# A change to a kernel

A Trainium2 kernel in raw Bass. Each change is traced through the code before it is run; then its result is given, and at the end why.

## The inputs

The reference program's inputs, by name, type and shape:

~~~text
x: float32 [16, 128, 512]
ctx_2048: float32 [16, 128, 512]
L0_attn_gamma: float32 [512]
L0_attn_Wq: float32 [512, 2048]
L0_attn_Wkv: float32 [512, 256]
L0_attn_Wo: float32 [2048, 512]
L0_xattn_w_in: float32 [384, 128]
L0_xattn_b_in: float32 [384]
L0_xattn_w_out: float32 [128, 128]
L0_xattn_b_out: float32 [128]
L0_xattn_w_ct: float32 [128, 128]
L0_xattn_b_ct: float32 [128]
L0_ffn_gate_w: float32 [2816, 512]
L0_ffn_down_w: float32 [512, 1408]
L0_ffn_gate_norm_w: float32 [512]
L0_ffn_down_norm_w: float32 [1408]
~~~

## The kernel

This version passes the check below. Parts that the changes do not touch are left out, as marked.

~~~python
import numpy as np
from contextlib import ExitStack
import concourse.bass as bass
from concourse import mybir
F32 = mybir.dt.float32
F32R = mybir.dt.float32r
BF16 = mybir.dt.bfloat16
ALU = mybir.AluOpType
ACT = mybir.ActivationFunctionType
AX = mybir.AxisListType
P = 128
B = 16
D = 512
KD = D // P
EPS = 1e-5
BIG = 1e30
H = 16
DH = 128
NG = 2
G = B // NG
HG = 4
U = H // HG
F = 1408
KF = F // P
def done(i, per, n, start=0):
    return i * per + n + 1 + start
def free(i, per, n):
    return i * per + n + 1
NQ = H * DH
PIECES = [(0, i * F, (i + 1) * F) for i in range(2 * KD)] + [(1, a * D, min(a + 3, KF) * D) for a in range(0, KF, 3)]
# ... lines 31 to 34 left out
def load_piece(sp, dram, n, to):
    i, lo, hi = PIECES[n]
    if i == 0:
        k, at = divmod(lo, 2 * F)
        return sp.dma_start(to[:, 0:hi - lo], dram["gateT"][k * P:(k + 1) * P, at:at + hi - lo])
    src = dram["downT"][lo // D * P:hi // D * P, :].rearrange("(k p) n -> p k n", p=P)
    return sp.dma_start(to[:, 0:hi - lo].rearrange("p (k n) -> p k n", n=D), src)
def norm_scales(nc, t, again, ctx):
    pool_done = ctx.enter_context(nc.semaphore("pool_done"))
    dve_done = ctx.enter_context(nc.semaphore("dve_done"))
    mv_done = ctx.enter_context(nc.semaphore("mv_done"))
    mean, var = t["mv"][:, :, 0], t["mv"][:, :, 1]
    half = t["half"][:, 0:1].to_broadcast([P, B])
    def gpsimd_part(pool):
        pool.wait_ge(dve_done, 1)
        pool.tensor_tensor(t["r1"][:, :], t["ve"][:, :], half, ALU.pow).then_inc(pool_done, 1)
        if again:
            pool.wait_ge(dve_done, 4)
            pool.tensor_tensor(t["r2"][:, :], t["ve"][:, :], half, ALU.pow).then_inc(pool_done, 1)
    def vector_part(dve, meanwhile=(lambda: None, lambda: None)):
# ... lines 55 to 57 left out
        dve.tensor_scalar(t["ve"][:, :], var, EPS, None, ALU.add).then_inc(dve_done, 1)
        meanwhile[0]()
        dve.wait_ge(pool_done, 1)
        if again:
            dve.tensor_tensor(t["r2"][:, :], t["r1"][:, :], t["r1"][:, :], ALU.mult).then_inc(dve_done, 1)
            dve.wait_ge(dve_done, 2)
            dve.tensor_tensor(t["r3"][:, :], t["r2"][:, :], var, ALU.mult).then_inc(dve_done, 1)
            dve.wait_ge(dve_done, 3)
            dve.tensor_scalar(t["ve"][:, :], t["r3"][:, :], EPS, None, ALU.add).then_inc(dve_done, 1)
            meanwhile[1]()
            dve.wait_ge(pool_done, 2)
            dve.tensor_tensor(t["scale"][:, :], t["r1"][:, :], t["r2"][:, :], ALU.mult).then_inc(dve_done, 1)
            dve.wait_ge(dve_done, 5)
        else:
            dve.tensor_copy(t["scale"][:, :], t["r1"][:, :]).then_inc(dve_done, 1)
            dve.wait_ge(dve_done, 2)
# ... lines 74 to 156 stand in the diff
    PAIRS = H // 2
# ... lines 158 to 163 stand in the diff
            return ctx.enter_context(nc.sbuf_tensor(f"a_{name}", shape, dt))
        def sem(name):
            return ctx.enter_context(nc.semaphore(f"a_{name}"))
        def bank(name):
            return ctx.enter_context(nc.psum_tensor(name, [P, 512], F32))
# ... lines 169 to 171 left out
        Yb = [bank(f"Yb{i}") for i in range(2)]
        xh = sb("xh", [P, NG, D], F32)
        xTh = sb("xTh", [P, KD, TK], F32R)
        xTl = sb("xTl", [P, KD, TK], F32R)
# ... lines 176 to 182 left out
        turned = sb("turned", [P, 512], F32)
        rmax = sb("rmax", [P, 16], F32)
# ... lines 185 to 196 stand in the diff
        xT_hi, v_hi = sem("xT_hi"), sem("v_hi")
        rot_parts, rot_ready, qh_ready, ql_ready = sem("rot_parts"), sem("rot_ready"), sem("qh_ready"), sem("ql_ready")
        s_full, s_shifted = sem("s_full"), sem("s_shifted")
        rmax_ready, mparts_ready, negm_ready = sem("rmax_ready"), sem("mparts_ready"), sem("negm_ready")
# ... lines 201 to 207 stand in the diff
            return not isinstance(g, int) or 0 <= g < G
        def before(g, s, k):
            return (g, s - k) if s >= k else (g - 1, s - k + STEPS)
# ... lines 211 to 221 left out
        def pairs_at(g, par, s):
            own = [(g, par, s + 3)] if s + 3 < PAIRS else []
# ... lines 224 to 232 stand in the diff
        def rbuf(par, r):
            return rot[(par * ROTS + r) % 2]
# ... lines 235 to 242 left out
        @block.tensor
        def _(pe):
            pe.sem_inc(s_shifted, SH0)
# ... lines 246 to 251 stand in the diff
                    for k in range(KD):
                        mm = pe.transpose(qbank(par, j)[:, k * P:(k + 1) * P], xh[:, j, k * P:(k + 1) * P], t["ident"][:, :])
                    mm.then_inc(q_full, 1)
            def project(out, w_hi, w_lo):
                for k in range(KD):
                    pe.matmul(out, w_hi(k), xTh[:, k, :], start=(k == 0), stop=False)
                    pe.matmul(out, w_hi(k), xTl[:, k, :], start=False, stop=False)
# ... lines 259 to 285 stand in the diff
                cols = slice(j * P, (j + 1) * P)
                pe.matmul(out, t["ident_b"][:, :], t["causal"][:, None, :].to_broadcast([P, HG, P]),
                          start=True, stop=False)
                pe.matmul(out, kh[par][:, cols], qh[u % 2][:, :, cols], start=False, stop=False)
# ... lines 290 to 295 stand in the diff
            def values(g, par, s):
                cols = slice(s % NG * P, (s % NG + 1) * P)
                pe.wait_ge(pl_ready, done(g, STEPS, s))
                pe.wait_ge(oN_ready, free(g, STEPS, s))
                pe.wait_ge(rl_ready, free(g, STEPS, s))
                pe.matmul(Lb[:, :], t["onesR"][:, :], ph[:, :], start=True, stop=False)
                pe.matmul(Lb[:, :], t["onesR"][:, :], pl[:, :], start=False, stop=True)
                pe.matmul(Ob[:, :], vh[par][:, cols], ph[:, :], start=True, stop=False)
                pe.matmul(Ob[:, :], vh[par][:, cols], pl[:, :], start=False, stop=False)
# ... lines 305 to 315 stand in the diff
                if real(pg):
                    shift(pg, ps)
# ... lines 318 to 323 left out
                late = s == STEPS - 3
                if real(pg) and not late:
# ... lines 326 to 333 stand in the diff
                if s == STEPS - 3 and real(g + 1):
                    keys_values(g + 1, 1 - par)
            groups(pe, step)
        @block.scalar
        def _(act):
# ... lines 339 to 344 stand in the diff
                act.activation(pr[:, :], Sb[s % 2][:, :], ACT.Exp, scale=DH ** -0.5).then_inc(pr_ready, 1)
                act.wait_ge(pr_ready, done(g, STEPS, s, PR0))
                act.activation(ph[:, :], pr[:, :], ACT.Copy).then_inc(ph_ready, 1)
            def reciprocals(g, s):
# ... lines 349 to 351 left out
                act.wait_ge(oN_ready, free(g, STEPS, s))
                act.activation(rl[:, :], Lb[:, :], ACT.Exp, scale=-1.0).then_inc(rl_ready, 1)
            def rotated_high(g, par, r):
                act.wait_ge(rot_ready, done(g, ROTS, r))
# ... lines 356 to 361 stand in the diff
                    for j in range(NG):
                        act.wait_ge(q_full, done(g + 1, USES, j))
                        act.activation(xTh[:, :, j * P:(j + 1) * P],
                                       qbank(1 - par, j)[:, :].rearrange("p (k c) -> p k c", k=KD), ACT.Copy).then_inc(xT_hi, 1)
                if s == STEPS - 2 and real(g + 1):
                    act.wait_ge(rot_parts, done(g + 1, 2 * ROTS + 1, 2))
                    act.activation(vh[1 - par][:, :], qbank(1 - par, KV)[:, TK:2 * TK], ACT.Copy).then_inc(v_hi, 1)
# ... lines 369 to 376 stand in the diff
                    act.activation(w_stage[:, 0:hi - lo], w_stage[:, 0:hi - lo], ACT.Abs,
                                   accum_out=t["w_part"][:, n:n + 1]).then_inc(w_summed, 1)
# ... lines 379 to 401 stand in the diff
                    pool.tensor_tensor(
                        Dg[0:32, :].rearrange("p (c i) -> p c i", i=32),
                        t["ident"][0:32, None, 0:32].to_broadcast([32, 16, 32]),
# ... lines 405 to 412 stand in the diff
            dve.sem_inc(q_free, QF0)
# ... lines 414 to 419 stand in the diff
                bank = qbank(par, n)
# ... lines 421 to 425 left out
                def product(dst, lo, hi, to, table, signal=rot_parts):
                    dve.tensor_tensor(dst[to:to + hi - lo, 0:width].rearrange("p (j c) -> p j c", c=P),
                                      bank[lo:hi, 0:width].rearrange("p (j c) -> p j c", c=P),
                                      t[table][lo:hi, None, :].to_broadcast([hi - lo, tokens, P]),
                                      ALU.mult).then_inc(signal, 1)
# ... lines 431 to 449 left out
            def normalise(g, s):
                dve.wait_ge(rl_ready, done(g, STEPS, s, RL0))
                dve.wait_ge(y_full, free(g, STEPS, s))
                dve.tensor_tensor(oN[:, s % 2, :], Ob[:, :], rl[:, :], ALU.mult).then_inc(oN_ready, 1)
            def add_to_x(g, s):
                dve.wait_ge(y_full, done(g, STEPS, s, Y0))
                if s >= NG:
                    dve.wait_ge(x_new, done(g, STEPS, s - NG, X0))
                xb = t["X"][:, bass.ds(g * NG + s % NG, 1), :].rearrange("p a d -> p (a d)")
                dve.tensor_tensor(xb, xb, Yb[s % 2][:, :], ALU.add).then_inc(x_new, 1)
            def statistics(group):
                dve.wait_ge(x_new, done(group, STEPS, STEPS - 1, X0))
# ... lines 462 to 468 stand in the diff
                if s == STEPS - 2 and real(g + 1):
                    dve.wait_ge(v_hi, done(g + 1, 1, 0))
                    dve.tensor_tensor(vl[1 - par][:, :], qbank(1 - par, KV)[:, TK:2 * TK], vh[1 - par][:, :].bitcast(F32),
                                      ALU.subtract).then_inc(q_free, 1)
# ... lines 473 to 499 stand in the diff
BAND = 64
TS = 64
NT = D // TS
PAIRS = XH // 2
WIN = 3 * TS
# ... lines 505 to 517 left out
def setup_cross(nc, t, dram):
    with ExitStack() as ctx:
        w_in = ctx.enter_context(nc.semaphore("w_in"))
        folded = ctx.enter_context(nc.semaphore("folded"))
        norm_gpsimd, norm_vector = norm_scales(nc, t, False, ctx)
# ... lines 523 to 525 left out
        block = ctx.enter_context(nc.Block())
# ... lines 527 to 530 left out
        def _(act):
            act.dma_start(band[:, :], dram["band"]).then_inc(band_in, 16)
            act.wait_ge(band_in, 16)
            act.activation(t["band"][:, :], band[:, :], ACT.Copy)
        @block.sync
        def _(sp):
            for name in names:
                sp.dma_start(t[name][:, :], dram[name]).then_inc(w_in, 16)
            sp.wait_ge(w_in, 16 * len(names))
        @block.tensor
        def _(pe):
            pe.wait_ge(w_in, 16 * len(names))
            pe.matmul(bv_out[:, 0:1], t["wout"][:, :], t["bv"][:, :], start=True, stop=True)
            pe.wait_ge(w_sized, 2)
            pe.matmul(bv_out[:, 2:4], t["ones"][:, :], w_size[:, :], start=True, stop=True).then_inc(folded, 1)
        @block.gpsimd
        def _(pool):
            norm_gpsimd(pool)
        @block.vector
        def _(dve):
            for i, first, last in ((0, 0, GATES), (1, GATES, len(PIECES))):
                dve.tensor_reduce(w_size[:, i:i + 1], t["w_part"][:, first:last], AX.X, ALU.add).then_inc(w_sized, 1)
            norm_vector(dve, (lambda: dve.memset(t["Vw"][1][:, :, :], 1.0),))
            dve.memset(t["Vw"][0][:, :, :], 1.0)
            dve.memset(t["mx"][:, :, :], 0.0)
            dve.wait_ge(w_in, 16 * len(names))
            dve.wait_ge(folded, 1)
            dve.tensor_tensor(t["bo"][:, :], bv_out[:, 0:1], t["bout"][:, :], ALU.add)
            for i in range(2):
                dve.tensor_scalar(w_mean[:, i:i + 1], bv_out[:, 2 + i:3 + i], 1.0 / (P * WIDTHS[i]), EPS, ALU.mult, ALU.max).then_inc(w_meant, 1)
            dve.wait_ge(w_meant, 2)
            dve.reciprocal(t["w_inv"][:, :], w_mean[:, :])
            dve.tensor_scalar(t["wf"][:, :], w_mean[:, :], 1.0 / 127.0, None, ALU.mult)
def real(b):
    return not isinstance(b, int) or 0 <= b < B
def cross(nc, t, dram):
    with ExitStack() as ctx:
        def sb(name, shape, dt):
            return ctx.enter_context(nc.sbuf_tensor(f"x_{name}", shape, dt))
        def sem(name):
            return ctx.enter_context(nc.semaphore(f"x_{name}"))
# ... lines 572 to 584 left out
        oN = sb("oN", [P, D], F32)
# ... lines 586 to 588 left out
        parts = {"q": nc.dram_tensor("q_parts", (3, P, D), BF16, kind="Internal").ap(),
                 "k": nc.dram_tensor("k_parts", (3, P, D), BF16, kind="Internal").ap()}
# ... lines 591 to 601 left out
        oU_scaled, oN_ready = sem("oU_scaled"), sem("oN_ready")
# ... lines 603 to 605 left out
        block = ctx.enter_context(nc.Block())
# ... lines 607 to 653 left out
            def project(b, half):
                wait(pe, x1_ready, b + 1)
                wait(pe, (q_rest, k_rest)[half], b)
                return pe.matmul(XY[:, half, :], t["wqk"][:, half * P:(half + 1) * P], x1[b % 2][:, :], start=True, stop=True)
# ... lines 658 to 776 left out
                pool.tensor_tensor(m3[half][:, 1, :], mr[half][:, :], t["ones"][0:32, 0:TS], ALU.mult).then_inc(m_mid, 1)
# ... lines 778 to 811 left out
            def keep(name, src, b, done_sem, read, runs, kept):
                wait(sp, read, runs * b)
                wait(sp, done_sem, b + 1)
                sp.dma_start(parts[name].rearrange("j p t -> p j t"), src[:, :, :]).then_inc(kept, 16)
# ... lines 816 to 849 left out
                dve.tensor_scalar(x1[b % 2][:, :], t["X"][:, b, :], t["scale"][:, b:b + 1], t["shift"][:, b:b + 1],
                                  ALU.mult, ALU.add).then_inc(x1_ready, 1)
# ... lines 852 to 903 left out
                            dve.scalar_tensor_tensor(out=t["X"][:, b - 3, :], in0=Ab[:, :], scalar=t["bct"][:, 0:1], in1=t["X"][:, b - 3, :],
                                                     op0=ALU.add, op1=ALU.add).then_inc(x_new, 1)
# ... lines 906 to 945 left out
        norm_gpsimd, norm_vector = norm_scales(nc, t, True, ctx)
        block = ctx.enter_context(nc.Block())
        @block.sync
        def _(sp):
            sp.dma_start(t["g1"][:, :], dram["g1"].rearrange("(a n) -> a n", a=1).to_broadcast([P, D])).then_inc(rows_in, 16)
            sp.dma_start(t["g2"][:, :], dram["g2"].rearrange("(a n) -> a n", a=1).to_broadcast([P, F])).then_inc(rows_in, 16)
            sp.wait_ge(rows_in, 32)
        @block.gpsimd
        def _(pool):
            norm_gpsimd(pool)
        @block.vector
        def _(dve):
            norm_vector(dve)
def ffn(nc, t, out):
    H0 = 2
    with ExitStack() as ctx:
        def sb(name, shape, dt):
            return ctx.enter_context(nc.sbuf_tensor(f"f_{name}", shape, dt))
        def sem(name):
            return ctx.enter_context(nc.semaphore(f"f_{name}"))
# ... lines 966 to 969 left out
        Yb = ctx.enter_context(nc.psum_tensor("Yf", [P, 512], F32))
# ... lines 971 to 998 left out
        y_full, x_done, out_done = sem("y_full"), sem("x_done"), sem("out_done")
        block = ctx.enter_context(nc.Block())
# ... lines 1001 to 1101 left out
                    pool.tensor_tensor(rms[:, :], hms[:, :], t["half"][:, :], ALU.pow).then_inc(rms_ready, 1)
# ... lines 1103 to 1113 left out
        def _(sp):
            with sp.Fori(0, B) as b:
                sp.wait_ge(x_done, b + 1)
                sp.dma_start(out[bass.ds(b, 1), :, :].rearrange("a t d -> t (a d)"),
                             t["X"][:, bass.ds(b, 1), :].rearrange("p a d -> p (a d)")).then_inc(out_done, 16)
            sp.wait_ge(out_done, 16 * B)
        @block.vector
        def _(dve):
# ... lines 1122 to 1127 left out
                dve.tensor_scalar(xn[:, :], row("X", b), t["scale"][:, bass.ds(b, 1)], t["shift"][:, bass.ds(b, 1)],
                                  ALU.mult, ALU.add).then_inc(xn_ready, 1)
# ... lines 1130 to 1152 left out
            def hidden(b, par, c):
                lo, hi = CHUNKS[c]
# ... lines 1155 to 1164 left out
            def hidden_maximum(b, c):
                lo, hi = CHUNKS[c]
# ... lines 1167 to 1222 left out
def program(nc, dram, out):
    with ExitStack() as ctx:
        def sb(name, shape, dt):
            return ctx.enter_context(nc.sbuf_tensor(name, shape, dt))
        t = {
            "X": sb("X", [P, B, D], F32),
            "ident": sb("ident", [P, P], F32), "ident_b": sb("ident_b", [P, P], BF16),
            "ones": sb("ones", [P, P], F32),
# ... lines 1231 to 1237 stand in the diff
        with ExitStack() as own:
            def sa(name, shape, dt):
                t[name] = own.enter_context(nc.sbuf_tensor(name, shape, dt))
            sa("cos", [P, P], F32)
            sa("onesR", [P, P], F32R)
            sa("Dg", [P, 512], F32R)
            sa("sinS", [P, P], F32)
# ... lines 1245 to 1255 stand in the diff
        t["gateQ"] = weights.enter_context(nc.sbuf_tensor("gateQ", [P, KD * 2 * F], BF16))
        t["downQ"] = weights.enter_context(nc.sbuf_tensor("downQ", [P, KF * D], BF16))
        t["wf"] = weights.enter_context(nc.sbuf_tensor("wf", [P, 2], F32))
        with ExitStack() as own:
            def sa(name, shape, dt):
                t[name] = own.enter_context(nc.sbuf_tensor(name, shape, dt))
# ... lines 1262 to 1273 left out
            t["Vw"] = [own.enter_context(nc.sbuf_tensor(f"Vw{i}", [P, NT, P], F32)) for i in range(2)]
# ... lines 1275 to 1278 left out
        with ExitStack() as own:
            def sa(name, shape, dt):
                t[name] = own.enter_context(nc.sbuf_tensor(name, shape, dt))
# ... lines 1282 to 1285 left out
def constants():
    inv = (1.0 / 10000.0 ** (np.arange(0, DH, 2, dtype=np.float32) / np.float32(DH))).astype(np.float32)
    angle = np.arange(P, dtype=np.float32)[None, :] * inv[:, None]
    cos, sin = np.cos(angle), np.sin(angle)
# ... lines 1290 to 1300 left out
def cross_layout(w_in, b_in, w_out, b_out, w_ct, b_ct):
    cols = (np.arange(XD)[:, None] + np.arange(XH)[None, :] * XD).reshape(-1)
    cols = np.concatenate([cols, P + cols])
    w_in, w_out = np.asarray(w_in), np.asarray(w_out)
    b_in, b_out, b_ct = np.asarray(b_in), np.asarray(b_out), np.asarray(b_ct)
    heads = np.array([[slot_of(p, hh) for p in range(PAIRS)] for hh in range(2)])
# ... lines 1307 to 1309 left out
    half = np.arange(P) // XD % 2
# ... lines 1311 to 1318 left out
def kernel(**inputs):
# ... lines 1320 to 1326 left out
    dram = {name[3:]: nc.dram_tensor(name, a.shape, mybir.dt.from_np(a.dtype), kind="ExternalInput").ap()
# ... lines 1328 to 1332 left out
~~~

## The check

Each version is built for the chip and then run in the instruction-level simulator with its race detector on. The run must end, and the outputs must be finite and agree with the reference within bounds. A version can fail by a data race, a semaphore race, a deadlock, NaN or inf, wrong values, a read of memory that it has not written, or a refusal by the build. The simulator fills memory that was never written with NaN and refuses most reads of bytes that still belong to an earlier tile.

## Change 1, to the kernel above

~~~diff
--- before.py
+++ after.py
@@ -74,83 +74,10 @@
         dve.scalar_tensor_tensor(out=t["shift"][:, :], in0=mean, scalar=-1.0, in1=t["scale"][:, :],
                                  op0=ALU.mult, op1=ALU.mult)
     return gpsimd_part, vector_part
-def setup_attention(nc, t, dram):
-    with ExitStack() as ctx:
-        def sem(name):
-            return ctx.enter_context(nc.semaphore(name))
-        QUARTER = B // 4
-        x_in = [sem(f"x_in{i}") for i in range(4)]
-        consts_in = sem("consts_in")
-        gamma_in = sem("gamma_in")
-        wq_in = [sem(f"wq_in{k}") for k in range(KD)]
-        wkv_in = sem("wkv_in")
-        hi_done = sem("hi_done")
-        const_set = sem("const_set")
-        stage = ctx.enter_context(nc.sbuf_tensor("stage", [P, KD * NQ], F32))
-        causal = ctx.enter_context(nc.sbuf_tensor("causal_f32", [P, P], F32))
-        wkv = ctx.enter_context(nc.sbuf_tensor("wkv", [P, KD, 2 * DH], F32))
-        stats_done = sem("stats_done")
-        norm_gpsimd, norm_vector = norm_scales(nc, t, True, ctx)
-        block = ctx.enter_context(nc.Block())
-        names = ("ident", "cos", "sinS")
-        @block.sync
-        def _(sp):
-            for i in range(4):
-                b = i * QUARTER
-                sp.dma_start(t["X"][:, b:b + QUARTER, :], dram["x"][b:b + QUARTER].rearrange("b t d -> t b d")).then_inc(x_in[i], 16)
-            for k in range(1, KD, 2):
-                sp.dma_start(stage[:, k * NQ:(k + 1) * NQ], dram["Wq"][k * P:(k + 1) * P, :]).then_inc(wq_in[k], 16)
-        @block.gpsimd
-        def _(pool):
-            with nc.allow_non_contiguous_dma(reason="512 numbers, once"):
-                pool.dma_start(t["gamma"][:, :], dram["gamma"].rearrange("(k p) -> p k", p=P)).then_inc(gamma_in, 16)
-            pool.dma_start(wkv[:, :, :], dram["Wkv"].rearrange("(k p) n -> p k n", p=P)).then_inc(wkv_in, 16)
-            for k in range(0, KD, 2):
-                pool.dma_start(stage[:, k * NQ:(k + 1) * NQ], dram["Wq"][k * P:(k + 1) * P, :]).then_inc(wq_in[k], 16)
-            for name in names:
-                pool.dma_start(t[name][:, :], dram[name]).then_inc(consts_in, 16)
-            pool.dma_start(causal[:, :], dram["causal"]).then_inc(consts_in, 16)
-            pool.memset(t["half"][:, :], -0.5).then_inc(const_set, 1)
-            pool.memset(t["Dg"][:, :].bitcast(F32), 0.0).then_inc(const_set, 1)
-            pool.wait_ge(const_set, 2)
-            norm_gpsimd(pool)
-        @block.scalar
-        def _(act):
-            act.wait_ge(gamma_in, 16)
-            act.wait_ge(wkv_in, 16)
-            for k in range(KD):
-                act.activation(t["WkvH"][:, k, :], wkv[:, k, :], ACT.Copy, scale=t["gamma"][:, k:k + 1]).then_inc(hi_done, 1)
-            for k in range(KD):
-                act.wait_ge(wq_in[k], 16)
-                act.activation(t["WqH"][:, k, :], stage[:, k * NQ:(k + 1) * NQ], ACT.Copy,
-                               scale=t["gamma"][:, k:k + 1]).then_inc(hi_done, 1)
-            act.wait_ge(consts_in, (len(names) + 1) * 16)
-            act.activation(t["ident_b"][:, :], t["ident"][:, :], ACT.Copy)
-            act.activation(t["causal"][:, :], causal[:, :], ACT.Copy)
-            act.dma_start(t["Wo"][:, :, :], dram["Wo"].rearrange("(h p) n -> p h n", p=P)).then_inc(t["wo_in"], 16)
-        @block.vector
-        def _(dve):
-            dve.memset(t["ones"][:, :], 1.0).then_inc(t["ones_set"], 1)
-            dve.wait_ge(t["ones_set"], 1)
-            dve.tensor_copy(t["onesR"][:, :], t["ones"][:, :])
-            dve.wait_ge(gamma_in, 16)
-            dve.wait_ge(wkv_in, 16)
-            for k in range(KD):
-                dve.wait_ge(hi_done, k + 1)
-                dve.scalar_tensor_tensor(out=t["WkvL"][:, k, :], in0=wkv[:, k, :], scalar=t["gamma"][:, k:k + 1],
-                                         in1=t["WkvH"][:, k, :].bitcast(F32), op0=ALU.mult, op1=ALU.subtract)
-            for b in range(B):
-                dve.wait_ge(x_in[b // QUARTER], 16)
-                dve.bn_stats(t["stats"][:, b, :], t["X"][:, b, :]).then_inc(stats_done, 1)
-            dve.wait_ge(stats_done, B)
-            def low_parts(first):
-                for k in (first, first + 1):
-                    dve.wait_ge(wq_in[k], 16)
-                    dve.wait_ge(hi_done, KD + k + 1)
-                    dve.scalar_tensor_tensor(out=t["WqL"][:, k, :], in0=stage[:, k * NQ:(k + 1) * NQ],
-                                             scalar=t["gamma"][:, k:k + 1], in1=t["WqH"][:, k, :].bitcast(F32),
-                                             op0=ALU.mult, op1=ALU.subtract)
-            norm_vector(dve, (lambda: low_parts(0), lambda: low_parts(2)))
+def plain_and_rounded(nc, ctx, name, shape):
+    with nc.sbuf_tensor(f"{name}_plain", shape, F32) as plain:
+        pass
+    return plain, ctx.enter_context(nc.sbuf_tensor(name, shape, F32R))
 def attention(nc, t, dram):
     STEPS = U * NG
     TK = NG * P
@@ -158,6 +85,8 @@
     KV = NG
     USES = NG + 1 + PAIRS
     ROTS = 1 + PAIRS
+    X_RUNS = ((0, NG), (NG, B // 2), (B // 2, B))
+    SUMMED_FIRST = len(PIECES) - STEPS
     QF0, QL0, SH0, PR0, OL0, RL0, ON0, Y0, X0, DG0 = 2, 2, 1, 2, 1, 1, 1, 2, 2, 1
     with ExitStack() as ctx:
         def sb(name, shape, dt):
@@ -185,12 +114,31 @@
         mparts = sb("mparts", [32, 4, 16], F32)
         negm = sb("negm", [32, 16], F32)
         Dg = t["Dg"]
-        pr = sb("pr", [P, 512], F32)
+        def two(name, shape):
+            return plain_and_rounded(nc, ctx, f"a_{name}", shape)
+        pr, pl = two("pr", [P, 512])
         ph = sb("ph", [P, 512], F32R)
-        pl = sb("pl", [P, 512], F32R)
         rl = sb("rl", [P, 512], F32)
-        oN = sb("oN", [P, 2, 512], F32)
+        oN, oL = two("oN", [P, 2, 512])
+        oH = sb("oH", [P, 2, 512], F32R)
+        causal = sb("causal", [P, P], F32)
         w_stage = sb("w_stage", [P, WIDEST], F32)
+        WqH, WqL, WkvH, WkvL = t["WqH"], t["WqL"], t["WkvH"], t["WkvL"]
+        Wq, Wkv = t["Wq"], t["Wkv"]
+        WoH = [sb(f"WoH{i}", [P, HG, D], F32R) for i in range(2)]
+        WoLp, WoL = zip(*(two(f"WoL{i}", [P, HG, D]) for i in range(2)))
+        wo_parts = nc.dram_tensor("wo_parts", (U, 2, P, HG * D), F32, kind="Internal").ap()
+        x_in = [sem(f"x_in{i}") for i in range(len(X_RUNS))]
+        gamma_in, consts_in, masks_in = sem("gamma_in"), sem("consts_in"), sem("masks_in")
+        wkv_in, wq_in = sem("wkv_in"), [sem(f"wq_in{c}") for c in range(U)]
+        const_set, onesR_set, masks_ready = sem("const_set"), sem("onesR_set"), sem("masks_ready")
+        kv_high, kv_low = sem("kv_high"), sem("kv_low")
+        wq0_high, wq0_low = sem("wq0_high"), sem("wq0_low")
+        wq_scaled, wq_high, wq_low = sem("wq_scaled"), sem("wq_high"), sem("wq_low")
+        stats_done, mv_done, norm_step, pow_done = sem("stats_done"), sem("mv_done"), sem("norm_step"), sem("pow_done")
+        shift_done, slot_free = sem("shift_done"), sem("slot_free")
+        wo_raw, wo_in = [sem(f"wo_raw{i}") for i in range(2)], [sem(f"wo_in{i}") for i in range(2)]
+        wo_high, wo_low, wo_kept = sem("wo_high"), sem("wo_low"), [sem(f"wo_kept{u}") for u in range(U)]
         w_in, w_summed = sem("w_in"), sem("w_summed")
         xh_ready = sem("xh_ready")
         q_full, q_free = sem("q_full"), sem("q_free")
@@ -201,7 +149,7 @@
         dg_ready = sem("dg_ready")
         pr_ready, ph_ready, pl_ready, ol_full = sem("pr_ready"), sem("ph_ready"), sem("pl_ready"), sem("ol_full")
         lnl_ready, rl_ready = sem("lnl_ready"), sem("rl_ready")
-        oN_ready = sem("oN_ready")
+        oN_ready, oH_ready, oL_ready = sem("oN_ready"), sem("oH_ready"), sem("oL_ready")
         y_full, x_new = sem("y_full"), sem("x_new")
         block = ctx.enter_context(nc.Block())
         def real(g):
@@ -224,9 +172,10 @@
             following = {STEPS - 2: [0, 1], STEPS - 1: [2]}.get(s, [])
             return [p for p in own + [(g + 1, 1 - par, m) for m in following] if real(p[0])]
         def summed_at(g, s):
-            first = len(PIECES) // 2
-            if isinstance(g, int) and g in (0, G - 1) and s < first:
-                return [s + (first if g else 0)]
+            if isinstance(g, int) and g == 0 and 3 <= s < 3 + SUMMED_FIRST:
+                return [s - 3]
+            if isinstance(g, int) and g == G - 1:
+                return [SUMMED_FIRST + s]
             return []
         def qbank(par, n):
             return Qb[(par * USES + n) % 2]
@@ -246,6 +195,8 @@
             pe.sem_inc(ol_full, OL0)
             pe.sem_inc(y_full, Y0)
             def transposes(g, par):
+                if isinstance(g, int) and g == 0:
+                    pe.wait_ge(consts_in, 16 * 3)
                 for j in range(NG):
                     pe.wait_ge(xh_ready, done(g, NG, j))
                     pe.wait_ge(q_free, free(g, USES, j))
@@ -259,27 +210,36 @@
                     mm = pe.matmul(out, w_lo(k), xTh[:, k, :], start=False, stop=(k == KD - 1))
                 return mm
             def keys_values(g, par):
+                if isinstance(g, int) and g == 0:
+                    pe.wait_ge(kv_low, KD)
                 pe.wait_ge(q_free, done(g, USES, NG - 1, QF0))
                 bank = qbank(par, KV)
-                project(bank[:, 0:TK], lambda k: t["WkvH"][:, k, 0:DH], lambda k: t["WkvL"][:, k, 0:DH])
+                project(bank[:, 0:TK], lambda k: WkvH[:, k, 0:DH], lambda k: WkvL[:, k, 0:DH])
                 for j in range(NG):
                     out = bank[:, TK + j * P:TK + (j + 1) * P]
                     cols = slice(j * P, (j + 1) * P)
                     for k in range(KD):
-                        pe.matmul(out, xTh[:, k, cols], t["WkvH"][:, k, DH:], start=(k == 0), stop=False)
-                        pe.matmul(out, xTh[:, k, cols], t["WkvL"][:, k, DH:], start=False, stop=False)
-                        mm = pe.matmul(out, xTl[:, k, cols], t["WkvH"][:, k, DH:], start=False, stop=(k == KD - 1))
+                        pe.matmul(out, xTh[:, k, cols], WkvH[:, k, DH:], start=(k == 0), stop=False)
+                        pe.matmul(out, xTh[:, k, cols], WkvL[:, k, DH:], start=False, stop=False)
+                        mm = pe.matmul(out, xTl[:, k, cols], WkvH[:, k, DH:], start=False, stop=(k == KD - 1))
                 mm.then_inc(q_full, 1)
             def project_pair(g, par, m):
                 n = NG + 1 + m
+                if isinstance(g, int) and g == 0:
+                    if m < 2:
+                        pe.wait_ge(wq0_low, KD)
+                    else:
+                        pe.wait_ge(wq_low, m - 1)
                 pe.wait_ge(q_free, free(g, USES, n))
                 for i in range(2):
                     cols = slice((2 * m + i) * DH, (2 * m + i + 1) * DH)
-                    mm = project(qbank(par, n)[:, i * TK:(i + 1) * TK], lambda k: t["WqH"][:, k, cols],
-                                 lambda k: t["WqL"][:, k, cols])
+                    mm = project(qbank(par, n)[:, i * TK:(i + 1) * TK], lambda k: WqH[:, k, cols],
+                                 lambda k: WqL[:, k, cols])
                 mm.then_inc(q_full, 1)
             def scores(g, par, s):
                 u, j = divmod(s, NG)
+                if isinstance(g, int) and (g, s) == (0, 0):
+                    pe.wait_ge(masks_ready, 2)
                 pe.wait_ge(ql_ready, done(g, ROTS, 2 * u + 2, QL0))
                 pe.wait_ge(pr_ready, free(g, STEPS, s))
                 out = Sb[s % 2][:, :]
@@ -290,6 +250,8 @@
                 pe.matmul(out, kh[par][:, cols], ql[u % 2][:, :, cols], start=False, stop=False)
                 pe.matmul(out, kl[par][:, cols], qh[u % 2][:, :, cols], start=False, stop=True).then_inc(s_full, 1)
             def shift(g, s):
+                if isinstance(g, int) and (g, s) == (0, 0):
+                    pe.wait_ge(onesR_set, 1)
                 pe.wait_ge(dg_ready, done(g, STEPS, s, DG0))
                 pe.matmul(Sb[s % 2][:, :], t["onesR"][:, :], Dg[:, :],
                           start=False, stop=True, skip_group_check=True).then_inc(s_shifted, 1)
@@ -305,11 +267,17 @@
                 pe.matmul(Ob[:, :], vl[par][:, cols], ph[:, :], start=False, stop=True).then_inc(ol_full, 1)
             def out_projection(g, s):
                 u = s // NG
-                pe.wait_ge(oN_ready, done(g, STEPS, s, ON0))
+                pe.wait_ge(oL_ready, done(g, STEPS, s))
+                if isinstance(g, int) and g == 0:
+                    pe.wait_ge(wo_low, HG * (u + 1))
+                else:
+                    pe.wait_ge(wo_in[u % 2], (g - 1) * (32 * U // 2) + 32 * (u // 2 + 1))
                 pe.wait_ge(x_new, free(g, STEPS, s))
                 for i in range(HG):
-                    mm = pe.matmul(Yb[s % 2][:, :], oN[:, s % 2, i * P:(i + 1) * P], t["Wo"][:, HG * u + i, :],
-                                   start=(i == 0), stop=(i == HG - 1))
+                    high, low = oH[:, s % 2, i * P:(i + 1) * P], oL[:, s % 2, i * P:(i + 1) * P]
+                    pe.matmul(Yb[s % 2][:, :], high, WoH[u % 2][:, i, :], start=(i == 0), stop=False)
+                    pe.matmul(Yb[s % 2][:, :], high, WoL[u % 2][:, i, :], start=False, stop=False)
+                    mm = pe.matmul(Yb[s % 2][:, :], low, WoH[u % 2][:, i, :], start=False, stop=(i == HG - 1))
                 mm.then_inc(y_full, 1)
             def step(g, par, s):
                 pg, ps = before(g, s, 1)
@@ -326,8 +294,6 @@
                     values(pg, par if s >= 1 else 1 - par, ps)
                 og, os = before(g, s, 2)
                 if real(og):
-                    if isinstance(og, int) and (og, os) == (0, 0):
-                        pe.wait_ge(t["wo_in"], 16)
                     out_projection(og, os)
                 if real(pg) and late:
                     values(pg, par, ps)
@@ -339,6 +305,38 @@
             act.preload_act_table_set("natural_log_exp_and_others")
             act.sem_inc(pr_ready, PR0)
             act.sem_inc(rl_ready, RL0)
+            with nc.allow_non_contiguous_dma(reason="512 numbers, once"):
+                act.dma_start(t["gamma"][:, :], dram["gamma"].rearrange("(k p) -> p k", p=P)).then_inc(gamma_in, 16)
+            def key_weights_high():
+                act.wait_ge(gamma_in, 16)
+                act.wait_ge(wkv_in, 16)
+                for k in range(KD):
+                    act.activation(WkvH[:, k, :], Wkv[:, k, :], ACT.Copy,
+                                   scale=t["gamma"][:, k:k + 1]).then_inc(kv_high, 1)
+            def first_query_weights_high():
+                act.wait_ge(wq_in[0], 16)
+                for k in range(KD):
+                    act.activation(WqH[:, k, 0:D], Wq[:, k, 0:D], ACT.Copy,
+                                   scale=t["gamma"][:, k:k + 1]).then_inc(wq0_high, 1)
+            def query_weights_high(m):
+                act.wait_ge(wq_in[m // 2], 16)
+                cols = slice(m * TK, (m + 1) * TK)
+                for k in range(KD):
+                    act.activation(Wq[:, k, cols], Wq[:, k, cols], ACT.Copy,
+                                   scale=t["gamma"][:, k:k + 1]).then_inc(wq_scaled, 1)
+                act.wait_ge(wq_scaled, KD * (m - 1))
+                act.activation(WqH[:, :, cols], Wq[:, :, cols], ACT.Copy).then_inc(wq_high, 1)
+            def masks():
+                act.wait_ge(consts_in, 16 * 3)
+                act.wait_ge(masks_in, 16)
+                act.activation(t["ident_b"][:, :], t["ident"][:, :], ACT.Copy).then_inc(masks_ready, 1)
+                act.activation(t["causal"][:, :], causal[:, :], ACT.Copy).then_inc(masks_ready, 1)
+            def out_weights_high(u):
+                act.wait_ge(wo_raw[u % 2], 16 * (u // 2 + 1))
+                act.activation(WoH[u % 2][:, :, :], WoLp[u % 2][:, :, :], ACT.Copy).then_inc(wo_high, 1)
+            def outputs_high(g, s):
+                act.wait_ge(oN_ready, done(g, STEPS, s, ON0))
+                act.activation(oH[:, s % 2, :], oN[:, s % 2, :], ACT.Copy).then_inc(oH_ready, 1)
             def exponentials(g, s):
                 act.wait_ge(s_shifted, done(g, STEPS, s, SH0))
                 act.wait_ge(ol_full, free(g, STEPS, s))
@@ -356,6 +354,9 @@
                 act.activation(rot_dst(True, False, par, r), rbuf(par, r)[:, 0:rot_width(r)], ACT.Copy).then_inc(qh_ready, 1)
             def step(g, par, s):
                 pg, ps = before(g, s, 1)
+                first = isinstance(g, int) and g == 0
+                if isinstance(g, int) and (g, s) == (-1, 0):
+                    key_weights_high()
                 if real(pg):
                     exponentials(pg, ps)
                 if s == STEPS - 3 and real(g + 1):
@@ -369,8 +370,24 @@
                     rotated_high(g + 1, 1 - par, 0)
                 if real(pg):
                     reciprocals(pg, ps)
+                if isinstance(g, int) and (g, s) == (-1, STEPS - 3):
+                    first_query_weights_high()
+                    query_weights_high(2)
+                    masks()
+                    query_weights_high(3)
+                if isinstance(g, int) and (g, s) == (-1, STEPS - 2):
+                    query_weights_high(4)
                 for pair_g, pair_par, m in pairs_at(g, par, s):
                     rotated_high(pair_g, pair_par, 1 + m)
+                if isinstance(g, int) and (g, s) == (-1, STEPS - 1):
+                    query_weights_high(5)
+                    query_weights_high(6)
+                if first and s == 0:
+                    query_weights_high(7)
+                if first and s in (1, 2, 5, 6):
+                    out_weights_high((0, 1, 2, 3)[(1, 2, 5, 6).index(s)])
+                if real(pg):
+                    outputs_high(pg, ps)
                 for n in summed_at(g, s):
                     i, lo, hi = PIECES[n]
                     act.wait_ge(w_in, 16 * (n + 1))
@@ -379,23 +396,121 @@
             groups(act, step)
         @block.sync
         def _(sp):
-            for n in range(len(PIECES)):
+            def rows(i):
+                lo, hi = X_RUNS[i]
+                sp.dma_start(t["X"][:, lo:hi, :], dram["x"][lo:hi].rearrange("b t d -> t b d")).then_inc(x_in[i], 16)
+            def query_weights(c):
+                sp.dma_start(Wq[:, :, c * D:(c + 1) * D],
+                             dram["Wq"][:, c * D:(c + 1) * D].rearrange("(k p) n -> p k n", p=P)).then_inc(wq_in[c], 16)
+            def out_weights(u):
+                sp.dma_start(WoLp[u % 2][:, :, :],
+                             dram["Wo"][u * HG * P:(u + 1) * HG * P, :].rearrange("(h p) n -> p h n", p=P)).then_inc(wo_raw[u % 2], 16)
+            def keep(u):
+                sp.wait_ge(wo_low, HG * (u + 1))
+                for part, src in ((0, WoH), (1, WoL)):
+                    sp.dma_start(wo_parts[u, part], src[u % 2][:, :, :].rearrange("p h n -> p (h n)").bitcast(F32)).then_inc(wo_kept[u], 16)
+            def slot_read(g, u):
+                sp.wait_ge(y_full, done(g, STEPS, NG * u + NG - 1, Y0))
+            def summed(n):
                 if n > 0:
                     sp.wait_ge(w_summed, n)
                 load_piece(sp, dram, n, w_stage).then_inc(w_in, 16)
+            rows(0)
+            sp.dma_start(Wkv[:, :, :], dram["Wkv"].rearrange("(k p) n -> p k n", p=P)).then_inc(wkv_in, 16)
+            for name in ("ident", "cos", "sinS"):
+                sp.dma_start(t[name][:, :], dram[name]).then_inc(consts_in, 16)
+            query_weights(0)
+            sp.dma_start(causal[:, :], dram["causal"]).then_inc(masks_in, 16)
+            query_weights(1)
+            rows(1)
+            query_weights(2)
+            query_weights(3)
+            rows(2)
+            out_weights(0)
+            out_weights(1)
+            keep(0)
+            summed(0)
+            keep(1)
+            slot_read(0, 0)
+            sp.wait_ge(wo_kept[0], 32)
+            out_weights(2)
+            summed(1)
+            summed(2)
+            slot_read(0, 1)
+            sp.wait_ge(wo_kept[1], 32)
+            out_weights(3)
+            summed(3)
+            keep(2)
+            summed(4)
+            keep(3)
+            for n in range(5, len(PIECES)):
+                summed(n)
         @block.gpsimd
         def _(pool):
+            pool.memset(t["half"][:, :], -0.5).then_inc(const_set, 1)
+            pool.memset(Dg[:, :].bitcast(F32), 0.0).then_inc(const_set, 1)
+            pool.wait_ge(const_set, 2)
             pool.sem_inc(dg_ready, DG0)
             pool.sem_inc(ql_ready, QL0)
+            def power(i, n):
+                lo, hi = X_RUNS[i]
+                pool.wait_ge(norm_step, 5 * i + (1, 4)[n])
+                pool.tensor_tensor(t[("r1", "r2")[n]][:, lo:hi], t["ve"][:, lo:hi], t["half"][:, 0:1].to_broadcast([P, hi - lo]),
+                                   ALU.pow).then_inc(pow_done, 1)
+            def query_weights_low(m):
+                pool.wait_ge(wq_high, m - 1)
+                cols = slice(m * TK, (m + 1) * TK)
+                pool.tensor_tensor(WqL[:, :, cols], Wq[:, :, cols], WqH[:, :, cols].bitcast(F32),
+                                   ALU.subtract).then_inc(wq_low, 1)
+            def out_weights_low(u, heads):
+                for i in heads:
+                    pool.wait_ge(wo_high, u + 1)
+                    pool.tensor_tensor(WoL[u % 2][:, i, :], WoLp[u % 2][:, i, :], WoH[u % 2][:, i, :].bitcast(F32),
+                                       ALU.subtract).then_inc(wo_low, 1)
+            def out_weights_again(g, u):
+                pool.wait_ge(y_full, done(g, STEPS, NG * u + NG - 1, Y0))
+                pool.sem_inc(slot_free, 1)
+                for part, dst in ((0, WoH), (1, WoL)):
+                    pool.dma_start(dst[u % 2][:, :, :].rearrange("p h n -> p (h n)"),
+                                   wo_parts[(u + 2) % U, part].bitcast(F32R)).then_inc(wo_in[u % 2], 16)
+            def outputs_low(g, s):
+                pool.wait_ge(oH_ready, done(g, STEPS, s))
+                pool.tensor_tensor(oL[:, s % 2, :], oN[:, s % 2, :], oH[:, s % 2, :].bitcast(F32), ALU.subtract).then_inc(oL_ready, 1)
             def rotated_low(g, par, r):
                 pool.wait_ge(qh_ready, done(g, ROTS, r))
                 pool.tensor_tensor(rot_dst(False, True, par, r), rbuf(par, r)[:, 0:rot_width(r)],
                                    rot_dst(True, False, par, r).bitcast(F32), ALU.subtract).then_inc(ql_ready, 1)
             def step(g, par, s):
+                og, os = before(g, s, 2)
+                if real(og):
+                    outputs_low(og, os)
+                wg, ws = before(g, s, 4)
+                if real(wg) and ws % NG == 0:
+                    u = ws // NG
+                    if isinstance(wg, int) and wg == 0:
+                        if u in (2, 3):
+                            pool.wait_ge(wo_kept[u - 2], 32)
+                            pool.wait_ge(wo_kept[u], 32)
+                            out_weights_again(wg, u)
+                    elif not isinstance(wg, int) or wg < G - 1 or u < 2:
+                        out_weights_again(wg, u)
+                first = isinstance(g, int) and g == 0
+                if isinstance(g, int) and (g, s) == (-1, 0):
+                    power(0, 0)
+                    power(0, 1)
+                if isinstance(g, int) and (g, s) == (-1, STEPS - 3):
+                    power(1, 0)
+                    query_weights_low(2)
+                if first and s in (4, STEPS - 2):
+                    out_weights_low(1 if s == 4 else 2, (2, 3))
+                if first and s == 2:
+                    out_weights_low(0, (2, 3))
                 pg, ps = before(g, s, 1)
                 if real(pg):
                     pool.wait_ge(ph_ready, done(pg, STEPS, ps))
                     pool.tensor_tensor(pl[:, :], pr[:, :], ph[:, :].bitcast(F32), ALU.subtract).then_inc(pl_ready, 1)
+                if first and s == STEPS - 1:
+                    out_weights_low(3, (0, 1))
                 if real(g):
                     pool.wait_ge(negm_ready, done(g, STEPS, s))
                     pool.wait_ge(s_shifted, free(g, STEPS, s))
@@ -405,8 +520,28 @@
                         negm[:, :, None].to_broadcast([32, 16, 32]), ALU.mult).then_inc(dg_ready, 1)
                 if s == STEPS - 2 and real(g + 1):
                     rotated_low(g + 1, 1 - par, 0)
+                if isinstance(g, int) and (g, s) == (-1, STEPS - 2):
+                    query_weights_low(3)
                 for pair_g, pair_par, m in pairs_at(g, par, s):
                     rotated_low(pair_g, pair_par, 1 + m)
+                if isinstance(g, int) and (g, s) == (-1, STEPS - 1):
+                    power(1, 1)
+                    query_weights_low(4)
+                if first and s == 0:
+                    query_weights_low(5)
+                    query_weights_low(6)
+                if first and s == 1:
+                    query_weights_low(7)
+                    out_weights_low(0, (0, 1))
+                if first and s == 3:
+                    out_weights_low(1, (0, 1))
+                    power(2, 0)
+                if first and s == 4:
+                    power(2, 1)
+                if first and s == STEPS - 3:
+                    out_weights_low(2, (0, 1))
+                if first and s == STEPS - 1:
+                    out_weights_low(3, (2, 3))
             groups(pool, step)
         @block.vector
         def _(dve):
@@ -414,6 +549,50 @@
             dve.sem_inc(oN_ready, ON0)
             dve.sem_inc(x_new, X0)
             half = P // 2
+            dve.memset(t["ones"][:, :], 1.0).then_inc(t["ones_set"], 1)
+            dve.wait_ge(t["ones_set"], 1)
+            dve.tensor_copy(t["onesR"][:, :], t["ones"][:, :]).then_inc(onesR_set, 1)
+            def row_statistics(i, lo, hi):
+                dve.wait_ge(x_in[i], 16)
+                for b in range(lo, hi):
+                    dve.bn_stats(t["stats"][:, b, :], t["X"][:, b, :]).then_inc(stats_done, 1)
+            def norm(i, n):
+                lo, hi = X_RUNS[i]
+                mean, var = t["mv"][:, lo:hi, 0], t["mv"][:, lo:hi, 1]
+                ve, r1, r2, r3 = (t[name][:, lo:hi] for name in ("ve", "r1", "r2", "r3"))
+                at = 5 * i
+                if n == 0:
+                    dve.wait_ge(stats_done, hi)
+                    for b in range(lo, hi):
+                        dve.bn_aggr(t["mv"][:, b, :], t["stats"][:, b, :]).then_inc(mv_done, 1)
+                    dve.wait_ge(mv_done, hi)
+                    dve.tensor_scalar(ve, var, EPS, None, ALU.add).then_inc(norm_step, 1)
+                elif n == 1:
+                    dve.wait_ge(pow_done, 2 * i + 1)
+                    dve.tensor_tensor(r2, r1, r1, ALU.mult).then_inc(norm_step, 1)
+                    dve.wait_ge(norm_step, at + 2)
+                    dve.tensor_tensor(r3, r2, var, ALU.mult).then_inc(norm_step, 1)
+                    dve.wait_ge(norm_step, at + 3)
+                    dve.tensor_scalar(ve, r3, EPS, None, ALU.add).then_inc(norm_step, 1)
+                else:
+                    dve.wait_ge(pow_done, 2 * i + 2)
+                    dve.tensor_tensor(t["scale"][:, lo:hi], r1, r2, ALU.mult).then_inc(norm_step, 1)
+                    dve.wait_ge(norm_step, at + 5)
+                    dve.scalar_tensor_tensor(out=t["shift"][:, lo:hi], in0=mean, scalar=-1.0, in1=t["scale"][:, lo:hi],
+                                             op0=ALU.mult, op1=ALU.mult).then_inc(shift_done, 1)
+            def key_weights_low():
+                dve.wait_ge(gamma_in, 16)
+                dve.wait_ge(wkv_in, 16)
+                for k in range(KD):
+                    dve.wait_ge(kv_high, k + 1)
+                    dve.scalar_tensor_tensor(out=WkvL[:, k, :], in0=Wkv[:, k, :], scalar=t["gamma"][:, k:k + 1],
+                                             in1=WkvH[:, k, :].bitcast(F32), op0=ALU.mult, op1=ALU.subtract).then_inc(kv_low, 1)
+            def first_query_weights_low():
+                dve.wait_ge(wq_in[0], 16)
+                for k in range(KD):
+                    dve.wait_ge(wq0_high, k + 1)
+                    dve.scalar_tensor_tensor(out=WqL[:, k, 0:D], in0=Wq[:, k, 0:D], scalar=t["gamma"][:, k:k + 1],
+                                             in1=WqH[:, k, 0:D].bitcast(F32), op0=ALU.mult, op1=ALU.subtract).then_inc(wq0_low, 1)
             def rotate(g, par, r):
                 n = KV + r
                 width = rot_width(r)
@@ -462,7 +641,14 @@
                 for b in range(group * NG, (group + 1) * NG):
                     dve.bn_stats(t["stats"][:, b, :], t["X"][:, b, :])
             def step(g, par, s):
+                if isinstance(g, int) and (g, s) == (-1, 0):
+                    row_statistics(0, *X_RUNS[0])
+                    norm(0, 0)
+                    norm(0, 1)
+                    norm(0, 2)
                 if s == STEPS - 2 and real(g + 1):
+                    if isinstance(g, int) and g == -1:
+                        dve.wait_ge(consts_in, 16 * 3)
                     rotate(g + 1, 1 - par, 0)
                 if real(g):
                     maxima(g, s)
@@ -473,27 +659,53 @@
                 pg, ps = before(g, s, 3)
                 if real(pg):
                     add_to_x(pg, ps)
+                if isinstance(g, int) and (g, s) == (0, 4):
+                    norm(2, 1)
                 if s == STEPS - 3 and real(g + 1):
                     for j in range(NG):
                         dve.wait_ge(xT_hi, done(g + 1, NG, j))
                         cols = slice(j * P, (j + 1) * P)
                         dve.tensor_tensor(xTl[:, :, cols], qbank(1 - par, j)[:, :].rearrange("p (k c) -> p k c", k=KD),
                                           xTh[:, :, cols].bitcast(F32), ALU.subtract).then_inc(q_free, 1)
+                if isinstance(g, int) and (g, s) == (-1, STEPS - 3):
+                    first_query_weights_low()
+                    row_statistics(1, *X_RUNS[1])
+                    norm(1, 0)
                 for pair_g, pair_par, m in pairs_at(g, par, s):
                     rotate(pair_g, pair_par, 1 + m)
                 pg, ps = before(g, s, 1)
                 if real(pg):
                     normalise(pg, ps)
+                if isinstance(g, int) and (g, s) == (-1, STEPS - 1):
+                    norm(1, 1)
+                if isinstance(g, int) and g == 0:
+                    if s < 3:
+                        lo = X_RUNS[2][0]
+                        row_statistics(2, lo + 3 * s, min(lo + 3 * s + 3, B))
+                    if s == 0:
+                        norm(1, 2)
+                    if s == 2:
+                        norm(2, 0)
+                    if s == STEPS - 3:
+                        norm(2, 2)
+                    if s == STEPS - 1:
+                        dve.wait_ge(shift_done, 3)
                 if isinstance(g, int) and g == G - 1 and s < G - 1:
                     statistics(s)
                 if isinstance(g, int) and g == G and s == 3:
                     statistics(G - 1)
                 if s == STEPS - 4 and real(g + 1):
+                    if isinstance(g, int) and g == -1:
+                        dve.wait_ge(shift_done, 1)
+                    if isinstance(g, int) and g == 0:
+                        dve.wait_ge(shift_done, 2)
                     for j in range(NG):
                         b = (g + 1) * NG + j
                         row = t["X"][:, bass.ds(b, 1), :].rearrange("p a d -> p (a d)")
                         dve.tensor_scalar(xh[:, j, :], row, t["scale"][:, bass.ds(b, 1)], t["shift"][:, bass.ds(b, 1)],
                                           ALU.mult, ALU.add).then_inc(xh_ready, 1)
+                    if isinstance(g, int) and g == -1:
+                        key_weights_low()
             groups(dve, step)
 XH = 8
 XD = P // XH
@@ -1231,7 +1443,6 @@
             "half": sb("half", [P, 1], F32), "w_part": sb("w_part", [P, len(PIECES)], F32),
             "stats": sb("stats", [P, B, 6], F32), "mv": sb("mv", [P, B, 2], F32),
         }
-        t["wo_in"] = ctx.enter_context(nc.semaphore("wo_in"))
         t["ones_set"] = ctx.enter_context(nc.semaphore("ones_set"))
         for name in ("ve", "r1", "r2", "r3", "scale", "shift"):
             t[name] = sb(name, [P, B], F32)
@@ -1245,11 +1456,9 @@
             sa("causal", [P, P], BF16)
             sa("gamma", [P, KD], F32)
             sa("WqH", [P, KD, NQ], F32R)
-            sa("WqL", [P, KD, NQ], F32R)
+            t["Wq"], t["WqL"] = plain_and_rounded(nc, own, "WqL", [P, KD, NQ])
             sa("WkvH", [P, KD, 2 * DH], F32R)
-            sa("WkvL", [P, KD, 2 * DH], F32R)
-            sa("Wo", [P, H, D], F32)
-            setup_attention(nc, t, dram)
+            t["Wkv"], t["WkvL"] = plain_and_rounded(nc, own, "WkvL", [P, KD, 2 * DH])
             attention(nc, t, dram)
         weights = ctx.enter_context(ExitStack())
         t["w_inv"] = weights.enter_context(nc.sbuf_tensor("w_inv", [P, 2], F32))
~~~

### Trace

1. Hunks in order.
- `setup_attention` is removed. `plain_and_rounded` is added: an F32 tensor that is released, then an F32R tensor of the same shape.
- `X_RUNS` = (0,2),(2,8),(8,16). With 12 `PIECES` and STEPS = 8, `SUMMED_FIRST` = 4.
- New buffers: `pr`/`pl` and `oN`/`oL` pairs, `oH`, F32 `causal`, `WoH`, `WoLp`/`WoL`, DRAM `wo_parts`, many semaphores.
- `summed_at` is re-timed. PE gets waits for group 0 and a three-term output projection.
- ACT gets high parts; SP gets loads, keeps and pieces; Pool gets powers, low parts and refills; DVE gets statistics, norms and low parts.
- `wo_in`, `Wo` and the setup call leave `program`; `Wq` and `Wkv` become plain views.

2. Normalisation counts. Run 0: `ve` makes `norm_step` 1, `power(0,0)` waits 1, `norm(0,1)` waits `pow_done` 1 and raises steps 2, 3, 4, `power(0,1)` waits 4, `norm(0,2)` waits `pow_done` 2 and makes 5. Run 1: steps 6 to 10; `power` waits 6 and 9, and DVE waits `pow_done` 3 and 4. Run 2: 11 to 15; `power` waits 11 and 14, DVE 5 and 6. Statistics for run 2 cover 8–10, 11–13, 14–15, so `stats_done` 16 is reached before `norm(2,0)` at (0,2). `power(2,0)` is Pool's (0,3), before DVE's (0,4). `xh` waits `shift_done` 1 for group 0, 2 for group 1, and 3 is waited at (0,7). Values and placement agree.

3. In-place key weights. Is `Wkv` overwritten while ACT reads it? DVE waits `kv_high` k+1 before writing `WkvL[:, k, :]`, which is ACT's completion for that k. PE waits `kv_low` 4. The first query block repeats this with `wq0_high` and `wq0_low`.

4. Query pairs 2 to 7. ACT scales `Wq` in place, waits `wq_scaled` 4(m-1) (4 for m=2, 24 for m=7), then rounds. Pool waits `wq_high` m-1 and subtracts in place; PE waits `wq_low` m-1. Pool does m=2 at (-1,5), 3 at (-1,6), 4 at (-1,7), 5 and 6 at (0,0), 7 at (0,1). `pairs_at` needs m=2 at (-1,7), m=3 at (0,0), m=7 at (0,4). Every producer is earlier, and `wq_in[m // 2]` matches the 512-column chunk.

5. Constants once protected by the setup block. Pool reads `t["ident"]` with no `consts_in` wait. It first waits `negm_ready`, from DVE, which waited `consts_in` 48 at (-1,6), so the chain covers it. PE waits 48 in `transposes`, `masks_ready` 2 in `scores`, `onesR_set` in `shift`. Pool waits `const_set` 2 before any later use of `Dg` or `half`. Three DMAs share `consts_in`, but every wait is for the full 48.

6. `pr`/`pl` alias. Exp of step s writes `pr` over the old `pl`. It waits `ol_full` s+1 with one initial count, so `values(s-1)` finished its matmuls. The Trainium skill's PE page says matmuls complete in program order, so both `Lb` and `Ob` reads of `pl` are over.

7. `oN`/`oL`/`oH` with two slots. `normalise(s)` waits `y_full` s+1; minus the two initial counts, projections up to s-2 are complete, and s-2 was the last reader of slot s%2. ACT writes `oH` only after `oN_ready`, so it inherits this. Pool waits `oH_ready`, PE waits `oL_ready`. ACT waits in its step s for DVE's `normalise(s-1)`, which needs ACT's earlier reciprocal and `y_full` s, reached by projection s-3 in PE step s-1. No circle.

8. First pass of the output weights.
- `WoLp[0]`, block 0: ACT high at (0,1), Pool low at (0,1) and (0,2), PE needs `wo_low` 4 at (0,2).
- Block 1: ACT high (0,2), Pool (0,3),(0,4), PE (0,4).
- Block 2: SP waits `y_full` 4 and `wo_kept[0]` 32 before the load; ACT at (0,5), Pool (0,5),(0,6), PE (0,6).
- Block 3: SP waits `y_full` 6 and `wo_kept[1]`; ACT (0,6), Pool twice at (0,7), PE (1,0).

`out_weights_high(2)` overwrites `WoH[0]` only after `wo_raw[0]` 32, hence after the keep DMAs read it.

9. Does SP's single queue close a cycle? ACT (0,4) waits `w_in` 32. SP's `summed(1)` is behind `keep(1)`, needing `wo_low` 8 from Pool (0,4); Pool there first needs `oH_ready` of step 2, from ACT (0,3). That is earlier. ACT (0,6) needs `wo_raw[1]` 32: SP needs `w_summed` 2 from (0,4), `y_full` 6 from PE (0,5). Earlier too. `keep(3)` follows only `w_summed` 4 and `wo_low` 16. Group 7 takes pieces 4 to 11, so `w_summed` reaches 12. No deadlock.

10. Refills. Each loads `(u + 2) % U` into slot u%2 and adds 32. Group 0 gives u=2,3; PE at (1,u=0) waits 32, at (1,u=2) 64, from (1,0). At g=2, u=0 it waits 96, from (1,2). The last is (7,u=1) and PE's last wait is 448 = 14·32: six groups give 12 refills per slot, plus group 0's one and group 7's one, 14. Both DMAs of a refill share a semaphore, but the next refill starts after a PE read that waited for the full value.

11. Do the refills need group 1 as an integer? The `wo_kept` waits sit under `isinstance(wg, int) and wg == 0`, reached at (1,0) and (1,2). `groups` is left out, as is whether (-1,0) runs. The printed code cannot settle either; with an integer group 1 all is ordered.

12. DMA legality. `keep` bitcasts F32R to F32, so no cast on SP. The refill has an F32R destination; the Trainium skill's DMA page says this always casts and must be SWDGE. It is issued by `pool`, so legal; the values are already rounded. New Pool compute operands are all SBUF. ACT and DVE in-place forms are elementwise.

13. Space. Persistent: about 34,996 bytes. `own`: 77,584. Printed attention buffers: 12,288 + 2,432 + 6,144 (`pr`, `ph`, `rl`) + 8,192 (`oN`, `oH`) + 512 + 6,144 (`w_stage`) + 32,768 = 68,480. Sum 181,060, against about 212,800 usable, leaving about 31,750 for the keys, values, queries and rotation buffers in left-out lines. Net growth while attention runs is 4,096 + 512 - 2,048 = 2,560 bytes, since `WoH` and `WoL` take the 32,768 bytes that `Wo` leaves. Keys, values, queries and two rotation buffers plausibly take 28,672; the total cannot be formed, so no refusal can be claimed.

14. Weighing. No printed count, order or operand fails. Residual risks are the unseen space, `groups`, and the released `plain` tensors sharing the addresses of the rounded ones. The riskiest new access is the refill DMA over `WoH`/`WoL`, closed by `pool.wait_ge(y_full, done(g, STEPS, NG * u + NG - 1, Y0))` together with the `wo_kept` waits. The forecast is a pass.

Verdict before the run: it passes the check (chance of passing: 77 in 100).

### Result

The version failed with a data race.

~~~text
RaceCondition: Single-core race (core 0)
WRITE(a_WoH0) without proper synchronization with prior op READ(a_WoH0) that updates a_wo_kept2 to 16, but this WRITE only waited on a_wo_kept2 >= 0. Both are SDMA packets (numbered per (queue, engine) ring, over the whole run, in the order their producers registered them): prior is packets on HWDGE queue of SP (qSPDynamicHW) engines 0,1,2,3,4,5,6,7,8,9,10,11,12,13,14,15 (#24 on engine 0); current is packets on SWDGE queue 0 (qPoolDynamic) engines 0,1,2,3,4,5,6,7,8,9,10,11,12,13,14,15 (#0 on engine 0): different DMA queues, and nothing but a waited semaphore orders packets across queues. Remed [cut]
Prior Instruction I-2950 :  SP DMACopy wait:S[a_wo_low]>=12 out=[dt.float32@wo_parts_set+1048576:[[2048, 128], [1, 2048]]] in=[dt.float32@a_WoH0_set:[[2048, 128], [1, 2048]]] queue=qSPDynamicHW mode=Copy oob_is_err=True cce_op=AluOpType.bypass single_packet=False ant_dge_precooked=True  update:S[a_wo_kept2]+=16
Current Instruction I-3127 :  PL DMACopy out=[dt.float32r@a_WoH0_set:[[2048, 128], [1, 2048]]] in=[dt.float32r@wo_parts_set:[[2048, 128], [1, 2048]]] queue=qPoolDynamic mode=Copy oob_is_err=True cce_op=AluOpType.bypass single_packet=False ant_dge_precooked=False  update:S[a_wo_in0]+=16
~~~

## Trying a fix

The current write, I-3127, is `out_weights_again` for u=2: it fills `WoH[0]` from `wo_parts[0, 0]`. The prior read, I-2950, is `keep(2)`: its offset 1048576 is `wo_parts[2, 0]`, and `wo_low` 12 is HG * 3. The write waited on `wo_kept2` only to 0; the remedy is cut. Step 11 asked about this but left it open. `before(g, s, 4)` puts group 0's u=2,3 at steps 0 and 2 of group 1, likely a loop value. Then `wg` is no int, and the `elif` the change added refills without the `wo_kept` waits, which belong there too. The same slip is in `out_projection`: steps 6 and 7 of group 0 fall in group 1, where the `else` wait is (0 - 1) * 64 + 64 = 0, and `wo_low` 16 is never awaited.

~~~diff
--- before.py
+++ after.py
@@ -272,4 +272,6 @@
                     pe.wait_ge(wo_low, HG * (u + 1))
                 else:
+                    if u == U - 1:
+                        pe.wait_ge(wo_low, HG * U)
                     pe.wait_ge(wo_in[u % 2], (g - 1) * (32 * U // 2) + 32 * (u // 2 + 1))
                 pe.wait_ge(x_new, free(g, STEPS, s))
@@ -494,4 +496,7 @@
                             out_weights_again(wg, u)
                     elif not isinstance(wg, int) or wg < G - 1 or u < 2:
+                        if u in (2, 3):
+                            pool.wait_ge(wo_kept[u - 2], 32)
+                            pool.wait_ge(wo_kept[u], 32)
                         out_weights_again(wg, u)
                 first = isinstance(g, int) and g == 0
~~~

Each refill of u=2,3 now waits for both keeps: the saved source and the last read of its slot. SP reaches `keep(2)` and `keep(3)` with `w_summed` 4 and `wo_low` 16, all from group 0, so Pool and PE in group 1 close no circle. The counts stay at 32 and 16, so later groups pass the waits at once. No buffer is added. A second hidden fault in left-out code remains possible; a pass is likely. Chance of passing: 84 in 100.

The patched version passed the check.

The run confirms that with both hunks the reported race is gone and no later fault stops the check; the patched version was not run on a chip. The Pool waits cure the fault. The PE hunk, untested alone, likely adds order already held: `oL_ready` follows Pool's block 3 low parts. "`wo_low` 16 is never awaited" holds for PE only: `keep(3)` waits for it. Nor need a keep be "the last read of its slot": PE reads too, under `y_full`. `groups` is not printed, so the loop over group 1 is inferred; that the `elif` emitted the refill is not, since the other branch would have waited for `wo_kept2`.

## Why change 1 failed

The deciding rule, in the message and on the Trainium skill's DMA page, is that only a waited completion semaphore orders DMAs of different queues; `y_full` orders PE's reads, not SP's. Before the change `Wo` was loaded once and never refilled. A chip could store block 0's bytes as block 2, which later refills would reload. That was not run, and the slip needs a late keep.

The trace in hindsight. Step 11 asked the right question and left it: "with an integer group 1 all is ordered". Step 14 then counted the guarded waits as the closing line, "together with the `wo_kept` waits", for a path where they do not exist, and its "No printed count, order or operand fails" was false. Step 10 counted only PE's reads of the slot before a refill, not SP's `keep` reads. Step 8 put block 3's projection at PE (1,0) without asking which branch of `out_projection` emits its wait.

The printed code pointed at the bare path. `real` returns true for a non-integer g, `(g - 1) * (32 * U // 2)` is written for every later group, and `elif not isinstance(wg, int)` has no `wo_kept` wait. At the first trip of a loop over the groups its `wg` would mean group 0 at run time. Asking which branch emits the (1,0) refill would have shown the risk, though not, with `groups` left out, that it is met.

Step 10's count holds: `wo_in` reaches 14 · 32 = 448.

To carry over. Where a wait is guarded by `isinstance` on a lagged index such as g - 1, trace the loop's first trip, in which the lagged symbolic index means the peeled group; and before a DMA overwrites a buffer, find what orders it after every earlier DMA that reads it, and not only after the compute reads: between SP's DMA and another queue's, as here, that must be a wait, direct or through another engine.
